# A change to a kernel

A Trainium2 kernel in raw Bass. Each change is traced through the code before it is run; then its result is given, and at the end why.

## The inputs

From the reference program:

~~~python
kernel_name = 'mk_macaron_d1_jaxref_r4_484ca6'
~~~

The reference program's inputs, by name, type and shape:

~~~text
L0_attn_x: float32 [32, 512, 256]
L0_attn_Wq: float32 [256, 256]
L0_attn_Wk: float32 [256, 256]
L0_attn_Wv: float32 [256, 256]
L0_attn_Wf: float32 [256, 256]
L0_attn_g_norm_w: float32 [64]
L0_attn_Wo: float32 [256, 256]
L0_ffn_m1: float32 [256, 64]
L0_ffn_m2: float32 [64, 16, 64]
L0_ffn_mb: float32 [16, 64]
L0_ffn_w1: float32 [256, 16, 64]
L0_ffn_w2: float32 [64, 16, 256]
L0_ffn_b2: float32 [256]
~~~

## The kernel

This version passes the check below. Parts that the changes do not touch are left out, as marked.

~~~python
from contextlib import ExitStack
import concourse.bass as bass
from concourse import mybir
P = 128
class Tile:
    def __init__(self, n0, base, tiles, i=None, unroll=2):
        self.n = n0 if i is None else i * unroll + n0
        self.row = self.n - base
        self.slot = n0 % 2
# ... lines 10 to 15 stand in the diff
        return not isinstance(self.n, int) or 0 <= self.n - lag < self.last
def after(eng, sem, tile, lag=0):
    if tile.has(lag):
        eng.wait_ge(sem, tile.n + (1 - lag))
def after_dma(eng, sems, tile, lag=0):
    if tile.has(lag):
# ... lines 22 to 28 stand in the diff
    high = max(o for _, o, _ in stages)
    def step(s, i=None):
        for stage, offset, extra in stages:
            if i is not None or 0 <= s + offset < tiles + extra:
                stage(Tile(base + s + offset, base, tiles, i, unroll))
    start = -(-(longest_lag - low) // unroll) * unroll
    trips = max((tiles - high - start) // unroll, 0)
    for s in range(-high, start):
        step(s)
    if trips:
        with eng.Fori(0, trips) as i:
            for s in range(unroll):
                step(start + s, i)
    for s in range(start + trips * unroll, tiles - low):
        step(s)
def build(nc, a, out, tiles, d_model, d_ff, d2, d_low, heads):
    f32, f16, bf16 = mybir.dt.float32, mybir.dt.float16, mybir.dt.bfloat16
# ... lines 46 to 48 left out
    KD = d_model // P
    KF = d_ff // P
    GROUPS = d_ff // d2
    BANK = 512
    EPS = 1e-5
    S_LOW = 64.0
    S_UP = 64.0
    S_DOWN = 16.0
    FFN_SCALE = 0.5 / (S_UP * S_DOWN)
# ... lines 58 to 60 left out
    HD = d_model // heads
    PAIRS = d_model // P
    CHUNKS = 4
    GATE = 1.0 / 8.0
    QK_SCALE = float(HD) ** -0.5
    MIDDLE = P // 2
    ctx = ExitStack()
    with ctx:
        def sb(name, shape, dt=f32):
            return ctx.enter_context(nc.sbuf_tensor(name, shape, dt))
        def sem(name):
            return ctx.enter_context(nc.semaphore(name))
        def pair(name):
            return [sem(f"{name}0"), sem(f"{name}1")]
        def four(name):
            return [sem(f"{name}{r}") for r in range(4)]
        def psum(scope, name, cols, dt=f32):
            return scope.enter_context(nc.psum_tensor(name, [P, cols], dt))
        ident16 = sb("ident16", [P, P], f16)
        far_ident = sb("far_ident", [P, P], bf16)
        w1_hl = sb("w1_hl", [P, 2, KD, d_ff], f16)
# ... lines 82 to 91 left out
        wqkfv_hl = sb("wqkfv_hl", [P, 2, KD, 4 * d_model], f16)
# ... lines 93 to 104 left out
        loaded = {n: sem(f"loaded_{n}") for n in names + ["b2", "wqkfv", "wo", "g"]}
        mb_rows_placed = sem("mb_rows_placed")
        ident_zeroed, ident_made = sem("ident_zeroed"), sem("ident_made")
        far_zeroed = sem("far_zeroed")
        consts_set = sem("consts_set")
        highs_made, lows_made = sem("highs_made"), sem("lows_made")
        mb_chain = sem("mb_chain")
        masks_zeroed, masks_made, wo_scaled = sem("masks_zeroed"), sem("masks_made"), sem("wo_scaled")
        with ExitStack() as staging:
            def st(name, shape, dt=f32):
                return staging.enter_context(nc.sbuf_tensor(name, shape, dt))
# ... lines 116 to 128 left out
            with nc.Block() as block:
                @block.sync
                def _(sp):
# ... lines 132 to 138 left out
                    sp.dma_start(mb_f[:, :], a["mb"].rearrange("(a x) y -> a (x y)", a=1)).then_inc(loaded["mb"], 16)
# ... lines 140 to 203 left out
                def _(act):
                    nc.scalar.preload_act_table_set("natural_log_exp_and_others")
                    act.wait_ge(loaded["m1"], 32)
                    nc.scalar.activation(m1_hl[:, 0], m1_f[:, :, :], ACT.Copy, scale=S_LOW).then_inc(highs_made, 1)
                    act.wait_ge(loaded["m2"], 32)
                    nc.scalar.activation(m2_high2[:, :], m2_f[:, :], ACT.Copy, scale=S_LOW).then_inc(highs_made, 1)
                    act.wait_ge(loaded["w1"], 16)
                    nc.scalar.activation(w1_hl[:, 0], w1_f[:, :, :], ACT.Copy, scale=S_UP).then_inc(highs_made, 1)
                    act.wait_ge(loaded["w2"], 32)
                    nc.scalar.activation(w2_hl[:, 0], w2_f[:, :, :], ACT.Copy, scale=S_DOWN).then_inc(highs_made, 1)
                    act.wait_ge(loaded["b2"], 16)
                    nc.scalar.activation(half_b2[:, :], b2_f[:, :], ACT.Copy, scale=0.5).then_inc(highs_made, 1)
                    act.wait_ge(loaded["wqkfv"], 64)
                    nc.scalar.activation(wqkfv_hl[:, 0], wqkfv_f[:, :, :, :].rearrange("p k n d -> p k (n d)"),
                                         ACT.Copy, scale=S_ATT).then_inc(highs_made, 1)
                    act.wait_ge(wo_scaled, 1)
                    nc.scalar.activation(wo_hl[:, 0], wo_f[:, :, :], ACT.Copy, scale=S_ATT).then_inc(highs_made, 1)
# ... lines 221 to 259 left out
        class Norm:
            def __init__(self, tag, x):
# ... lines 262 to 267 left out
                self.xn_hl = sb(f"{tag}_xn_hl", [P, 2, 2, d_model], f16)
                self.xT_hl = sb(f"{tag}_xT_hl", [P, 4, 2, KD, P], f16)
                self.loaded = pair(f"{tag}_x_loaded")
                self.stats_made, self.moments_made = sem(f"{tag}_stats_made"), sem(f"{tag}_moments_made")
# ... lines 272 to 278 stand in the diff
            def stats(self, dve, t, made=None):
                after(dve, self.centred, t, lag=2)
                after(dve, self.var_eps_made, t, lag=2)
                if made is None:
                    after_dma(dve, self.loaded, t)
                else:
                    after(dve, made, t)
                nc.vector.bn_stats(self.stats_sb[:, t.slot], self.x[:, t.slot]).then_inc(self.stats_made, 1)
# ... lines 287 to 290 left out
            def centre(self, pool, t):
# ... lines 292 to 297 left out
                                        ALU.pow).then_inc(self.rstd_made, 1)
                nc.gpsimd.tensor_tensor(self.xc[:, t.slot], self.x[:, t.slot],
                                        self.moments[:, t.slot, 0:1].broadcast_to([P, d_model]), ALU.subtract
                                        ).then_inc(self.centred, 1)
# ... lines 302 to 308 stand in the diff
                after(dve, self.high_made, t)
# ... lines 310 to 327 stand in the diff
                for lp, rp in ((0, 0), (0, 1), (1, 0)):
                    last = nc.tensor.matmul(dst, left(lp, k), right(rp, k), start=(k == 0 and lp == rp),
                                            stop=(k == blocks - 1 and lp == 1))
            return last
        def ffn_phase(src, dst, base, projected=None):
            src_t = src.rearrange("(t p) d -> t p d", p=P)
# ... lines 334 to 355 stand in the diff
                qkvf_stored = pair("qkvf_stored")
            low_hl = fb("low_hl", [P, 2, P], f16)
            runmax = fb("runmax", [P, d_ff])
            unpicked = fb("unpicked", [P, 2, d_ff], bf16)
            midT_hl = fb("midT_hl", [P, 2, 2, KF, P], f16)
            with nc.Block() as block:
                @block.sync
                def _(sp):
                    def load_residual(t):
                        after(sp, out_made, t, lag=2)
                        sp.dma_start(x_res[:, t.slot], src_t[t.row]).then_inc(res_loaded[t.slot], 16)
                    def store(t):
                        after(sp, out_made, t)
# ... lines 369 to 374 stand in the diff
                        stages += [(store_projected, -6)]
                    pipeline(sp, stages, tiles, base, UNROLL, LONGEST_LAG)
                    if projected is not None:
                        for s in range(2):
                            sp.wait_ge(qkvf_stored[s], 16 * tiles // 2)
                    for s in range(2):
                        sp.wait_ge(out_stored[s], 16 * (base + tiles) // 2)
                @block.gpsimd
                def _(pool):
# ... lines 384 to 387 left out
                    stages = [(add_bias, -1), (lambda t: norm.centre(pool, t), 5)]
                    if projected is not None:
                        stages += [(lambda t: norm2.centre(pool, t), -2)]
                    pipeline(pool, stages, tiles, base, UNROLL, LONGEST_LAG)
                @block.scalar
                def _(act):
# ... lines 394 to 400 stand in the diff
                        after(act, logits_done, t, lag=2)
# ... lines 402 to 429 stand in the diff
                    groups = runmax[:, :].rearrange("p (g d) -> p g d", g=GROUPS)
                    def first_max(t):
                        after(dve, logits_done, t)
                        nc.vector.tensor_tensor_scan(runmax[:, :], restart[:, :], logits_ps[:, :], FLOOR,
                                                     ALU.add, ALU.max).then_inc(runmax_made, 1)
                    def reached(t):
# ... lines 436 to 439 left out
                    def reject(t):
                        after(dve, step_made, t)
                        after(dve, mid_picked, t, lag=2)
                        nc.vector.tensor_tensor(
                            unpicked[:, t.slot].rearrange("p (g d) -> p g d", g=GROUPS),
                            step[:, :, 0:d2], step[:, :, 1:d2 + 1],
# ... lines 446 to 452 stand in the diff
                        after(dve, low_high_made, t)
                        nc.vector.tensor_tensor(low_hl[d_low:P, t.slot], low_ps[d_low:P, :],
                                                low_hl[d_low:P, t.slot], ALU.subtract).then_inc(low_low_made, 1)
                    def finish(t):
                        after(dve, res_done, t)
                        after(dve, res_biased, t)
                        after_dma(dve, out_stored, t, lag=2)
# ... lines 460 to 476 stand in the diff
                    def mask_logits(t):
                        after(pe, low_low_made, t)
                        after(pe, low_h1_made, t)
                        after(pe, runmax_made, t, lag=1)
                        for c in range(2):
                            cols = slice(c * BANK, (c + 1) * BANK)
                            nc.tensor.matmul(logits_ps[:, cols], low_hl[:, t.slot], m2_high2[:, cols],
                                             start=True, stop=False)
                            last = nc.tensor.matmul(logits_ps[:, cols], low_h1[:, t.slot], m2_low_mb[:, cols],
# ... lines 486 to 497 stand in the diff
                    def pick(t):
# ... lines 499 to 547 stand in the diff
            dst_t = dst.rearrange("(t p) d -> t p d", p=P)
            base, UNROLL, LONGEST_LAG = 0, 4, 6
            D = d_model
# ... lines 551 to 564 stand in the diff
            qkv = fb("qkv", [P, 4, 3, D])
            gate = fb("gate", [P, 4, D])
            absgate = fb("absgate", [P, 2, D])
# ... lines 568 to 575 left out
            decay_col = fb("decay_col", [P, 4, PAIRS])
            St = fb("St", [P, 4, D])
            kT_StT = fb("kT_StT", [P, 4, 2, PAIRS, P])
            PtT = fb("PtT", [P, 2, PAIRS, P])
            masked = fb("masked", [P, 2, 2, 2, PAIRS * P])
            logit = fb("logit", [P, 2, D])
# ... lines 582 to 588 left out
            o_raw = fb("o_raw", [P, 2, D])
# ... lines 590 to 598 left out
            S = {n: sem(n) for n in (
# ... lines 600 to 608 left out
            def heads_of(ap):
                return ap.rearrange("p (h m) -> p h m", h=heads)
            def pairs_of(ap):
                return ap.rearrange("p (a c) -> p a c", a=PAIRS)
# ... lines 613 to 616 left out
            def after_chunk(eng, sem, t, counted, lag=0):
                chunk = (t.chunk - lag) % CHUNKS
                if chunk in counted and t.has(lag):
                    seq = t.seq + (t.chunk - lag) // CHUNKS
                    eng.wait_ge(sem, seq * len(counted) + chunk - counted[0] + 1)
            def after_last_chunk(eng, sem, t, counted, lag):
                if (t.chunk - lag) % CHUNKS not in counted:
                    lag += 1
                after_chunk(eng, sem, t, counted, lag)
            with nc.Block() as block:
                @block.sync
                def _(sp):
                    def load_gate(t):
                        after(sp, S["gate_logsig"], t, lag=4)
                        sp.dma_start(gate[:, t.ring], projected[t.row, :, 3]).then_inc(gate_loaded[t.ring], 16)
                    def load_qkv(t):
                        after(sp, S["o_done"], t, lag=4)
                        sp.dma_start(qkv[:, t.ring], projected[t.row, :, 0:3]).then_inc(qkv_loaded[t.ring], 16)
                    def load_residual(t):
                        after(sp, S["att_res_added"], t, lag=2)
                        sp.dma_start(x_res[:, t.slot], src_t[t.row]).then_inc(res_loaded[t.slot], 16)
                    def store(t):
                        after(sp, S["att_res_added"], t)
                        sp.dma_start(dst_t[t.row], x_out[:, t.slot]).then_inc(out_stored[t.slot], 16)
                    pipeline(sp, [(load_residual, -3), (load_qkv, 2), (load_gate, 6), (store, -4)],
                             tiles, base, UNROLL, LONGEST_LAG)
                    for s in range(2):
                        sp.wait_ge(out_stored[s], 16 * tiles // 2)
# ... lines 645 to 679 left out
                def _(act):
                    nc.scalar.preload_act_table_set("natural_log_exp_and_others")
                    def gate_abs(t):
                        after_ring_dma(act, gate_loaded, t)
                        nc.scalar.activation(absgate[:, t.slot], gate[:, t.ring], ACT.Abs
                                             ).then_inc(S["gate_abs"], 1)
                    def gate_softplus(t):
# ... lines 687 to 702 left out
                    def exp_sums(t):
# ... lines 704 to 708 left out
                        nc.scalar.activation(expG[:, t.ring], G_ps, ACT.Exp).then_inc(S["expG_made"], 1)
                        if t.chunk:
                            after_chunk(act, S["decay_own_made"], t, LATER, lag=4)
                            nc.scalar.activation(decay_rows[:, t.ring], decay_ps, ACT.Exp
# ... lines 713 to 719 stand in the diff
                        after(act, S["B_done"], t, lag=4)
                        nc.scalar.activation(kT_StT[:, t.ring],
                                             bank_T[:, :].rearrange("p (n a t) -> p n a t", n=2, a=PAIRS),
                                             ACT.Copy).then_inc(S["T_made"], 1)
                    def softmax_exp(t):
# ... lines 725 to 727 left out
                        for h in range(heads):
                            cols = slice(h * HD, (h + 1) * HD)
                            last = nc.scalar.activation(prob[:, t.slot, cols], logit[:, t.slot, cols], ACT.Exp,
                                                        bias=minus_top[:, t.slot, h:h + 1],
                                                        accum_out=total[:, t.slot, h:h + 1])
                        last.then_inc(S["prob_made"], 1)
                    def evacuate_PtT(t):
                        after(act, S["PtT_done"], t)
                        after(act, S["o_done"], t, lag=2)
                        nc.scalar.activation(PtT[:, t.slot], pairs_of(PtT_ps), ACT.Copy).then_inc(S["PtT_made"], 1)
                    def square(t):
# ... lines 739 to 742 left out
                    def o_high(t):
                        after(act, S["o_norm_made"], t)
                        after(act, S["oT_done"], t, lag=2)
                        nc.scalar.activation(o_hl[:, t.slot, 0], o_norm[:, t.slot], ACT.Copy
                                             ).then_inc(S["o_high_made"], 1)
                    def evacuate_oT(t):
# ... lines 749 to 756 stand in the diff
                def _(dve):
                    def gate_logsig(t):
                        after(dve, S["gate_ln"], t)
                        after(dve, S["gate_low"], t, lag=2)
                        after(dve, S["keep_made"], t, lag=2)
                        nc.vector.scalar_tensor_tensor(logsig[:, t.slot], gate[:, t.ring], 0.0, lnone[:, t.slot],
                                                       ALU.min, ALU.subtract).then_inc(S["gate_logsig"], 1)
# ... lines 764 to 770 left out
                    def mask_AB(t):
                        has_A, has_B = t.has(0), t.has(2)
                        which = slice(0 if has_A else 1, 2 if has_B else 1)
# ... lines 774 to 778 left out
                        nc.vector.tensor_tensor(
                            masked[:, t.slot, :, which].rearrange("p z b (a t) -> p z (b a) t", a=PAIRS),
                            pair_ps[:, :, which].rearrange("p z b (a t) -> p z (b a) t", a=PAIRS),
                            causal[:, :].rearrange("p (z b t) -> p z b t", z=1, b=1
                                                   ).broadcast_to([P, 2, count * PAIRS, P]),
                            ALU.mult).then_inc(S["AB_masked"], 1)
                    def scale_logits(t):
# ... lines 786 to 792 stand in the diff
                        nc.vector.tensor_reduce(minus_top[:, t.slot], heads_of(logit[:, t.slot]), AX.X, ALU.max,
                                                negate=True).then_inc(S["minus_top_made"], 1)
                    def invert_totals(t):
# ... lines 796 to 798 left out
                    def add_states(t):
# ... lines 800 to 810 left out
                    def decay_Hk(t):
                        if t.chunk:
# ... lines 813 to 815 left out
                            nc.vector.tensor_tensor(state[:, t.slot, 0], state_sum[:, 0],
                                                    pairs_of(decay_own[:, t.ring]), ALU.mult
                                                    ).then_inc(S["Hk_made"], 1)
                    def decay_Hv(t):
                        if t.chunk:
# ... lines 821 to 823 left out
                            for a in range(PAIRS):
                                last = nc.vector.scalar_tensor_tensor(
                                    state[:, t.slot, 1, a], state_sum[:, 1, a], decay_col[:, t.ring, a:a + 1],
                                    own_head[:, :], ALU.mult, ALU.mult)
                            last.then_inc(S["Hv_made"], 1)
                    def divide_o(t):
# ... lines 830 to 836 stand in the diff
                        after(dve, S["o_sq_made"], t)
                        nc.vector.tensor_reduce(o_sum[:, t.slot], heads_of(o_sq[:, t.slot]), AX.X, ALU.add
                                                ).then_inc(S["o_sum_made"], 1)
                    def o_low(t):
# ... lines 841 to 843 left out
                    def finish(t):
                        after(dve, S["proj_done"], t)
                        after_dma(dve, res_loaded, t)
                        after_dma(dve, out_stored, t, lag=2)
                        nc.vector.scalar_tensor_tensor(x_out[:, t.slot], out_ps, HD ** 0.5 / S_ATT,
# ... lines 849 to 855 stand in the diff
                def _(pe):
                    def transpose_kSt(t):
                        after_ring_dma(pe, qkv_loaded, t)
                        after(pe, S["St_made"], t)
                        after(pe, S["T_made"], t, lag=1)
                        for n, rows in enumerate((qkv[:, t.ring, 1], St[:, t.ring])):
                            for a in range(PAIRS):
                                at = (n * PAIRS + a) * P
                                last = nc.tensor.transpose(bank_T[:, at:at + P], rows[:, a * P:(a + 1) * P],
                                                           ident32[:, :])
                        last.then_inc(S["T_done"], 1)
                    def head_products(which, left, right, done):
                        for z in range(2):
                            rows = slice(z * HD, (z + 1) * HD)
                            for a in range(PAIRS):
                                last = nc.tensor.matmul(pair_ps[:, z, which, a * P:(a + 1) * P],
                                                        left(rows, a), right(rows, a), start=True, stop=True)
                        last.then_inc(done, 1)
                    def products_A(t):
# ... lines 875 to 877 left out
                        head_products(0, lambda r, a: kT_StT[r, t.ring, 0, a], lambda r, a: qT[r, a], S["A_done"])
                    def products_B(t):
                        after(pe, S["PtT_made"], t)
# ... lines 881 to 908 stand in the diff
                            after_last_chunk(pe, S["state_sum_made"], t, EARLIER, lag=1)
                            k, v = qkv[:, t.ring, 1], qkv[:, t.ring, 2]
                            for n, (left, right) in enumerate(((k, St[:, t.ring]), (St[:, t.ring], v))):
                                for a in range(PAIRS):
                                    cols = slice(a * P, (a + 1) * P)
                                    at = (n * PAIRS + a) * P
                                    last = nc.tensor.matmul(bank_state[:, at:at + P], left[:, cols], right[:, cols],
                                                            start=True, stop=True)
                            last.then_inc(S["update_done"], 1)
                    def log_gate_sums(t):
# ... lines 919 to 923 left out
                        for part in range(2):
                            last = nc.tensor.matmul(G_ps, ramp16[:, :], now[:, part],
                                                    start=(part == 0), stop=(part == 1))
                        if t.chunk:
                            terms = [(late16, past), (early16, now)]
                            for n, (ones, gates) in enumerate(terms):
                                for part in range(2):
                                    last = nc.tensor.matmul(decay_ps, ones[:, :], gates[:, part],
# ... lines 932 to 943 stand in the diff
                            last.then_inc(S["decay_col_done"], 1)
# ... lines 945 to 951 stand in the diff
                                last = nc.tensor.transpose(oT_ps[:, at:at + P], o_hl[:, t.slot, part, k * P:(k + 1) * P],
                                                           ident16[:, :])
                        last.then_inc(S["oT_done"], 1)
                    def project_out(t):
# ... lines 956 to 958 left out
                        three(out_ps, lambda p, k: oT[:, t.slot, p, k], lambda p, k: wo_hl[:, p, k],
                              KD).then_inc(S["proj_done"], 1)
                    def transpose_Pt(t):
                        after(pe, S["Pt_made"], t)
                        after(pe, S["att_res_added"], t, lag=4)
                        for a in range(PAIRS):
# ... lines 965 to 972 stand in the diff
        norm = Norm("ffn", x_in)
        norm2 = Norm("att", x_out)
        res_loaded, out_stored = pair("res_loaded"), pair("out_stored")
        low_done, low_high_made = sem("low_done"), sem("low_high_made")
        low_h1_made, low_low_made = sem("low_h1_made"), sem("low_low_made")
        logits_done, runmax_made, step_made = sem("logits_done"), sem("runmax_made"), sem("step_made")
        unpicked_made, mid_picked = sem("unpicked_made"), sem("mid_picked")
        mid_high_made, mid_low_made = sem("mid_high_made"), sem("mid_low_made")
        res_done, res_biased, out_made = sem("res_done"), sem("res_biased"), sem("out_made")
        x1 = nc.dram_tensor("x1", [tiles * P, d_model], f32, kind="Internal").ap()
        x2 = nc.dram_tensor("x2", [tiles * P, d_model], f32, kind="Internal").ap()
        projected = nc.dram_tensor("projected", [tiles, P, 4, d_model], f32, kind="Internal").ap()
# ... lines 985 to 992 left out
def kernel(**inputs):
# ... lines 994 to 1006 left out
    tokens, d_model = arrays["in_L0_attn_x"].shape
# ... lines 1008 to 1013 left out
~~~

## The check

Each version is built for the chip and then run in the instruction-level simulator with its race detector on. The run must end, and the outputs must be finite and agree with the reference within bounds. A version can fail by a data race, a semaphore race, a deadlock, NaN or inf, wrong values, a read of memory that it has not written, or a refusal by the build. The simulator fills memory that was never written with NaN and refuses most reads of bytes that still belong to an earlier tile. The race detector takes semaphore waits and drains, with what follows from them, as order. Queue order serves between TensorE's matmuls and transposes, except in the row-tile case below; on another engine it does not order a compute instruction's write after an earlier compute instruction's read, whatever the distance. It also counts as data races, when nothing orders them, two engines on one PSUM bank and 32-partition quadrant, reads included; two matmuls from different row tiles of one tiling mode into one bank and quadrant; and two Pool instructions in which different Q7 cores both read or both write the same 16 partitions, the cores being counted from each operand's start partition. A wait on an engine's compute instruction covers its earlier compute instructions. Most reads of SBUF or PSUM bytes last written under another tensor's name are refused, padding included.

## Change 1, to the kernel above

~~~diff
--- before.py
+++ after.py
@@ -10,6 +10,7 @@
         self.half = n0 // 2 if i is None else i * (unroll // 2) + n0 // 2
         self.ring = n0 % 4
         self.chunk = (n0 - base) % 4
+        self.quarter = n0 // 4 if i is None else i * (unroll // 4) + n0 // 4
         self.seq = (n0 - base) // 4 if i is None else i * (unroll // 4) + (n0 - base) // 4
         self.last = base + tiles
     def has(self, lag):
@@ -22,7 +23,8 @@
         eng.wait_ge(sems[tile.slot], tile.half * 16 + 16 * (1 - lag // 2))
 def after_ring_dma(eng, sems, tile, lag=0):
     if tile.has(lag):
-        eng.wait_ge(sems[tile.ring], tile.seq * 16 + 16 * (1 - lag // 4))
+        back, ring = divmod(tile.ring - lag, 4)
+        eng.wait_ge(sems[ring], tile.quarter * 16 + 16 * (1 + back))
 def pipeline(eng, stages, tiles, base, unroll, longest_lag):
     stages = [(*entry, 0)[:3] for entry in stages]
     low = min(o for _, o, _ in stages)
@@ -272,7 +274,7 @@
                 self.var_eps_made, self.rstd_made = sem(f"{tag}_var_eps_made"), sem(f"{tag}_rstd_made")
                 self.centred = sem(f"{tag}_centred")
                 self.high_made, self.low_made = sem(f"{tag}_xn_high_made"), sem(f"{tag}_xn_low_made")
-                self.xT_done, self.xT_made = sem(f"{tag}_xT_done"), sem(f"{tag}_xT_made")
+                self.xT_turned = four(f"{tag}_xT_turned")
             def load(self, sp, t, src_t):
                 after(sp, self.centred, t, lag=2)
                 sp.dma_start(self.x[:, t.slot], src_t[t.row]).then_inc(self.loaded[t.slot], 16)
@@ -302,7 +304,7 @@
             def high(self, act, t):
                 after(act, self.rstd_made, t)
                 after(act, self.centred, t)
-                after(act, self.xT_done, t, lag=2)
+                after_ring_dma(act, self.xT_turned, t, lag=2)
                 nc.scalar.activation(self.xn_hl[:, t.slot, 0], self.xc[:, t.slot], ACT.Copy,
                                      scale=self.rstd[:, t.slot]).then_inc(self.high_made, 1)
             def low(self, dve, t):
@@ -310,18 +312,13 @@
                 nc.vector.scalar_tensor_tensor(self.xn_hl[:, t.slot, 1], self.xc[:, t.slot], self.rstd[:, t.slot],
                                                self.xn_hl[:, t.slot, 0], ALU.mult,
                                                ALU.subtract).then_inc(self.low_made, 1)
-            def transpose(self, pe, t, xT_ps):
-                after(pe, self.low_made, t)
-                after(pe, self.xT_made, t, lag=1)
-                for part in range(2):
-                    for k in range(KD):
-                        at = (part * KD + k) * P
-                        last = nc.tensor.transpose(xT_ps[:, at:at + P],
-                                                   self.xn_hl[:, t.slot, part, k * P:(k + 1) * P], ident16[:, :])
-                last.then_inc(self.xT_done, 1)
-            def evacuate(self, act, t, xT_ps):
-                after(act, self.xT_done, t)
-                nc.scalar.activation(self.xT_hl[:, t.ring], xT_ps, ACT.Copy).then_inc(self.xT_made, 1)
+            def ready_to_turn(self, act, t, read):
+                after(act, self.low_made, t)
+                after(act, read, t, lag=4)
+            def turn(self, act, t):
+                act.dma_start_transpose(self.xT_hl[:, t.ring].rearrange("p n k t -> p (n k) t"),
+                                        self.xn_hl[:, t.slot].rearrange("p n d -> p (n d)")
+                                        ).then_inc(self.xT_turned[t.ring], 16)
         def three(dst, left, right, blocks):
             last = None
             for k in range(blocks):
@@ -334,22 +331,20 @@
             dst_t = dst.rearrange("(t p) d -> t p d", p=P)
             UNROLL, LONGEST_LAG = 8, 4
             D = d_model
-            MIDS = 1 if projected is not None else 2
             scope = ExitStack()
             def fb(name, shape, dt=f32):
                 return scope.enter_context(nc.sbuf_tensor(f"{name}_{base}", shape, dt))
             logits_ps = psum(scope, f"logits_ps_{base}", 2 * BANK)
-            mid_ps = [psum(scope, f"mid_ps{s}_{base}", 2 * BANK) for s in range(MIDS)]
-            front_ps = psum(scope, f"front_ps_{base}", BANK)
-            res_ps = psum(scope, f"res_ps_{base}", BANK)
-            xT_ps = front_ps[:, 0:BANK // 2].bitcast(f16)
-            low_ps = front_ps[:, BANK // 2:BANK // 2 + P]
+            mid_ps = [psum(scope, f"mid_ps{s}_{base}", 2 * BANK) for s in range(2)]
+            res_bank = psum(scope, f"res_bank_{base}", BANK)
+            res_ps = res_bank[:, 0:D]
             PER_BANK = BANK // P
-            x1T_ps = res_ps[:, BANK // 2:BANK].bitcast(f16)
             xT_hl = norm.xT_hl
-            if projected is not None:
-                qk_ps = psum(scope, "qk_ps", BANK)
-                vf_ps = psum(scope, "vf_ps", BANK)
+            if projected is None:
+                low_ps = psum(scope, f"low_ps_{base}", BANK)[:, 0:P]
+            else:
+                low_ps = res_bank[:, D:D + P]
+                qkvf_ps = psum(scope, "qkvf_ps", BANK)
                 qkvf_out = scope.enter_context(nc.sbuf_tensor("qkvf_out", [P, 2, 4, D], f32))
                 qk_projected, vf_projected = sem("qk_projected"), sem("vf_projected")
                 swish_made, vf_scaled = sem("swish_made"), sem("vf_scaled")
@@ -369,6 +364,7 @@
                         sp.dma_start(dst_t[t.row], x_out[:, t.slot]).then_inc(out_stored[t.slot], 16)
                     def store_projected(t):
                         after(sp, vf_scaled, t)
+                        after(sp, swish_made, t)
                         sp.dma_start(projected[t.row], qkvf_out[:, t.slot]).then_inc(qkvf_stored[t.slot], 16)
                     stages = [(lambda t: norm.load(sp, t, src_t), 6), (load_residual, 0), (store, -2)]
                     if projected is not None:
@@ -394,7 +390,7 @@
                     def mid_high(t):
                         after(act, mid_picked, t)
                         after(act, res_done, t, lag=2)
-                        nc.scalar.activation(midT_hl[:, t.slot, 0], mid_ps[t.slot % MIDS][:, :], ACT.Relu
+                        nc.scalar.activation(midT_hl[:, t.slot, 0], mid_ps[t.slot][:, :], ACT.Relu
                                              ).then_inc(mid_high_made, 1)
                     def low_high(t):
                         after(act, low_done, t)
@@ -402,28 +398,25 @@
                         nc.scalar.activation(low_hl[:, t.slot], low_ps, ACT.Copy).then_inc(low_high_made, 1)
                         nc.scalar.activation(low_h1[0:d_low, t.slot], low_ps[0:d_low, :],
                                              ACT.Copy).then_inc(low_h1_made, 1)
-                    def evacuate_xT(t):
-                        after(act, mid_picked, t, lag=4)
-                        norm.evacuate(act, t, xT_ps)
-                    def evacuate_x1T(t):
-                        after(act, vf_projected, t, lag=4)
-                        norm2.evacuate(act, t, x1T_ps)
                     def swish(t):
                         after(act, qk_projected, t)
-                        after_dma(act, qkvf_stored, t, lag=2)
-                        nc.scalar.activation(qkvf_out[:, t.slot, 0:2], qk_ps[:, :].rearrange("p (n d) -> p n d", n=2),
+                        nc.scalar.activation(qkvf_out[:, t.slot, 0:2], qkvf_ps[:, :].rearrange("p (n d) -> p n d", n=2),
                                              ACT.Silu, scale=1.0 / S_ATT).then_inc(swish_made, 1)
                     def scale_vf(t):
                         after(act, vf_projected, t)
-                        nc.scalar.activation(qkvf_out[:, t.slot, 2:4], vf_ps[:, :].rearrange("p (n d) -> p n d", n=2),
+                        after_dma(act, qkvf_stored, t, lag=2)
+                        nc.scalar.activation(qkvf_out[:, t.slot, 2:4], qkvf_ps[:, :].rearrange("p (n d) -> p n d", n=2),
                                              ACT.Copy, scale=1.0 / S_ATT).then_inc(vf_scaled, 1)
                     high = (lambda t: norm.high(act, t), 4)
+                    ready = (lambda t: norm.ready_to_turn(act, t, mid_picked), 3)
+                    turn = (lambda t: norm.turn(act, t), 3)
                     if projected is not None:
                         nc.scalar.preload_act_table_set("silu_and_others")
-                        stages = [high, (lambda t: norm2.high(act, t), -3), (low_high, 2), (mid_high, 0),
-                                  (evacuate_xT, 3), (evacuate_x1T, -4), (swish, -5), (scale_vf, -5)]
+                        stages = [high, (lambda t: norm2.ready_to_turn(act, t, qk_projected), -4),
+                                  (lambda t: norm2.high(act, t), -3), (lambda t: norm2.turn(act, t), -4),
+                                  ready, (mid_high, 0), (scale_vf, -5), (low_high, 2), turn, (swish, -5)]
                     else:
-                        stages = [high, (low_high, 2), (mid_high, 0), (evacuate_xT, 3)]
+                        stages = [high, (low_high, 2), ready, (mid_high, 0), turn]
                     pipeline(act, stages, tiles, base, UNROLL, LONGEST_LAG)
                 @block.vector
                 def _(dve):
@@ -446,7 +439,7 @@
                             ALU.is_ge).then_inc(unpicked_made, 1)
                     def mid_low(t):
                         after(dve, mid_high_made, t)
-                        nc.vector.scalar_tensor_tensor(midT_hl[:, t.slot, 1], mid_ps[t.slot % MIDS][:, :], 0.0,
+                        nc.vector.scalar_tensor_tensor(midT_hl[:, t.slot, 1], mid_ps[t.slot][:, :], 0.0,
                                                        midT_hl[:, t.slot, 0], ALU.max,
                                                        ALU.subtract).then_inc(mid_low_made, 1)
                     def low_low(t):
@@ -460,17 +453,22 @@
                         if projected is not None:
                             after(dve, norm2.centred, t, lag=2)
                         nc.vector.scalar_tensor_tensor(x_out[:, t.slot],
-                                                       res_ps[:, 0:d_model], FFN_SCALE,
+                                                       res_ps, FFN_SCALE,
                                                        x_res[:, t.slot], ALU.mult, ALU.add).then_inc(out_made, 1)
+                    def low_of_x1(t):
+                        after(dve, norm.stats_made, t, lag=-8)
+                        after(dve, norm2.stats_made, t, lag=-1)
+                        norm2.low(dve, t)
                     stages = [(finish, -2), (lambda t: norm.stats(dve, t), 5), (low_low, 2), (first_max, 1),
                               (reached, 1), (lambda t: norm.aggregate(dve, t), 5),
                               (lambda t: norm.low(dve, t), 4), (reject, 1), (mid_low, 0)]
                     if projected is not None:
-                        stages = [(finish, -2), (lambda t: norm.stats(dve, t), 5), (low_low, 2),
-                                  (lambda t: norm2.stats(dve, t, out_made), -2), (first_max, 1), (reached, 1),
+                        stages = [(finish, -2), (lambda t: norm.stats(dve, t), 5),
+                                  (lambda t: norm2.stats(dve, t, out_made), -2),
+                                  (low_of_x1, -3),
                                   (lambda t: norm.aggregate(dve, t), 5), (lambda t: norm2.aggregate(dve, t), -2),
-                                  (lambda t: norm2.low(dve, t), -3), (lambda t: norm.low(dve, t), 4),
-                                  (reject, 1), (mid_low, 0)]
+                                  (lambda t: norm.low(dve, t), 4), (mid_low, 0), (low_low, 2), (first_max, 1),
+                                  (reached, 1), (reject, 1)]
                     pipeline(dve, stages, tiles, base, UNROLL, LONGEST_LAG)
                 @block.tensor
                 def _(pe):
@@ -486,12 +484,12 @@
                                                     start=False, stop=True)
                         last.then_inc(logits_done, 1)
                     def up(t):
-                        after(pe, mid_low_made, t, lag=MIDS)
+                        after(pe, mid_low_made, t, lag=2)
                         for c in range(KF):
                             cols = slice(c * P, (c + 1) * P)
                             for k in range(KD):
                                 for wp, xp in ((0, 0), (0, 1), (1, 0)):
-                                    nc.tensor.matmul(mid_ps[t.slot % MIDS][:, cols], w1_hl[:, wp, k, cols],
+                                    nc.tensor.matmul(mid_ps[t.slot][:, cols], w1_hl[:, wp, k, cols],
                                                      xT_hl[:, t.ring, xp, k],
                                                      start=(c % PER_BANK == 0 and k == 0 and wp == xp),
                                                      stop=False, skip_group_check=True)
@@ -499,49 +497,47 @@
                         after(pe, unpicked_made, t)
                         for c in range(KF):
                             cols = slice(c * P, (c + 1) * P)
-                            last = nc.tensor.matmul(mid_ps[t.slot % MIDS][:, cols], unpicked[:, t.slot, cols],
+                            last = nc.tensor.matmul(mid_ps[t.slot][:, cols], unpicked[:, t.slot, cols],
                                                     far_ident[:, :], start=False, stop=True,
                                                     skip_group_check=True)
                         last.then_inc(mid_picked, 1)
                     def low_rank(t):
-                        after(pe, norm.xT_made, t)
+                        after_ring_dma(pe, norm.xT_turned, t)
                         after(pe, low_low_made, t, lag=1)
                         after(pe, low_h1_made, t, lag=1)
+                        if projected is not None:
+                            after(pe, out_made, t, lag=4)
                         three(low_ps, lambda p, k: m1_hl[:, p, k], lambda p, k: xT_hl[:, t.ring, p, k],
                               KD).then_inc(low_done, 1)
                     def down(t):
                         after(pe, mid_low_made, t)
                         after(pe, out_made, t, lag=1)
                         if projected is not None:
-                            after(pe, norm2.xT_made, t, lag=3)
-                        three(res_ps[:, 0:d_model],
+                            after(pe, low_h1_made, t, lag=-3)
+                            after(pe, low_low_made, t, lag=-3)
+                        three(res_ps,
                               lambda p, k: midT_hl[:, t.slot, p, k], lambda p, k: w2_hl[:, p, k],
                               KF).then_inc(res_done, 1)
-                    def transpose_x(t):
-                        after(pe, low_h1_made, t, lag=1)
-                        after(pe, low_low_made, t, lag=1)
-                        norm.transpose(pe, t, xT_ps)
-                    def transpose_x1(t):
-                        after(pe, out_made, t, lag=-2)
-                        norm2.transpose(pe, t, x1T_ps)
                     def project_qk(t):
-                        after(pe, norm2.xT_made, t)
-                        after(pe, swish_made, t, lag=1)
+                        after(pe, vf_scaled, t)
                         x1T = norm2.xT_hl
                         for a in range(PAIRS):
                             cols = slice(a * P, (a + 1) * P)
-                            three(qk_ps[:, cols], lambda p, k: wqkfv_hl[:, p, k, cols],
+                            three(qkvf_ps[:, cols], lambda p, k: wqkfv_hl[:, p, k, cols],
                                   lambda p, k: x1T[:, t.ring, p, k], KD)
-                        three(qk_ps[:, D:2 * D], lambda p, k: x1T[:, t.ring, p, k],
+                        three(qkvf_ps[:, D:2 * D], lambda p, k: x1T[:, t.ring, p, k],
                               lambda p, k: wqkfv_hl[:, p, k, D:2 * D], KD).then_inc(qk_projected, 1)
                     def project_vf(t):
-                        after(pe, vf_scaled, t, lag=1)
-                        three(vf_ps[:, :], lambda p, k: norm2.xT_hl[:, t.ring, p, k],
+                        after_ring_dma(pe, norm2.xT_turned, t)
+                        after(pe, swish_made, t, lag=1)
+                        three(qkvf_ps[:, :], lambda p, k: norm2.xT_hl[:, t.ring, p, k],
                               lambda p, k: wqkfv_hl[:, p, k, 2 * D:4 * D], KD).then_inc(vf_projected, 1)
-                    stages = [(mask_logits, 1), (low_rank, 2), (up, 0), (pick, 0), (transpose_x, 3)]
                     if projected is not None:
-                        stages += [(transpose_x1, -4), (project_qk, -5), (project_vf, -5)]
-                    pipeline(pe, stages + [(down, -1)], tiles, base, UNROLL, LONGEST_LAG)
+                        stages = [(up, 0), (pick, 0), (project_vf, -5), (low_rank, 2), (mask_logits, 1),
+                                  (project_qk, -5), (down, -1)]
+                    else:
+                        stages = [(mask_logits, 1), (low_rank, 2), (up, 0), (pick, 0), (down, -1)]
+                    pipeline(pe, stages, tiles, base, UNROLL, LONGEST_LAG)
             scope.close()
         def attention_phase(src, projected, dst):
             src_t = src.rearrange("(t p) d -> t p d", p=P)
@@ -551,14 +547,15 @@
             scope = ExitStack()
             def fb(name, shape, dt=f32):
                 return scope.enter_context(nc.sbuf_tensor(name, shape, dt))
-            bank_rows = psum(scope, "bank_rows", BANK)
+            bank_logits = psum(scope, "bank_logits", BANK)
             bank_pair = psum(scope, "bank_pair", 2 * BANK)
             bank_T = psum(scope, "bank_T", BANK)
             bank_state = psum(scope, "bank_state", BANK)
             bank_G = psum(scope, "bank_G", BANK)
-            bank_16 = psum(scope, "bank_16", BANK)
+            bank_o = psum(scope, "bank_o", BANK)
             bank_ends = psum(scope, "bank_ends", BANK)
-            oT_ps = bank_16[:, 0:BANK].bitcast(f16)[:, 0:2 * D]
+            L_ps, col_ps = bank_logits[:, 0:D], bank_logits[:, D:D + PAIRS]
+            o_ps, oT_ps = bank_o[:, 0:D], bank_o[:, D:2 * D].bitcast(f16)
             out_ps, PtT_ps = bank_ends[:, 0:D], bank_ends[:, D:2 * D]
             G_ps, decay_ps = bank_G[:, 0:D], bank_G[:, D:2 * D]
             pair_ps = bank_pair[:, :].rearrange("p (z b c) -> p z b c", z=2, b=2)
@@ -713,7 +710,7 @@
                                                  ).then_inc(S["decay_rows_made"], 1)
                             after_chunk(act, S["decay_col_done"], t, LATER)
                             after_chunk(act, S["Hv_made"], t, LATER, lag=4)
-                            nc.scalar.activation(decay_col[:, t.ring], bank_16[:, 0:PAIRS], ACT.Exp
+                            nc.scalar.activation(decay_col[:, t.ring], col_ps, ACT.Exp
                                                  ).then_inc(S["decay_col_made"], 1)
                     def evacuate_T(t):
                         after(act, S["T_done"], t)
@@ -749,8 +746,8 @@
                         after(act, S["oT_done"], t)
                         after(act, S["proj_done"], t, lag=2)
                         nc.scalar.activation(oT[:, t.slot], oT_ps, ACT.Copy).then_inc(S["oT_made"], 1)
-                    pipeline(act, [(gate_abs, 4), (evacuate_PtT, -1), (square, -2), (gate_softplus, 4),
-                                   (evacuate_T, 1), (softmax_exp, 0), (o_high, -2), (evacuate_oT, -3),
+                    pipeline(act, [(evacuate_PtT, -1), (evacuate_T, 1), (square, -2), (gate_abs, 4),
+                                   (gate_softplus, 4), (softmax_exp, 0), (o_high, -2), (evacuate_oT, -3),
                                    (gate_high, 4), (exp_sums, 2)],
                              tiles, base, UNROLL, LONGEST_LAG)
                 @block.vector
@@ -786,7 +783,7 @@
                         after(dve, S["L_done"], t)
                         after(dve, S["expG_made"], t)
                         after(dve, S["prob_made"], t, lag=2)
-                        nc.vector.scalar_tensor_tensor(logit[:, t.slot], bank_rows[:, 0:D], QK_SCALE,
+                        nc.vector.scalar_tensor_tensor(logit[:, t.slot], L_ps, QK_SCALE,
                                                        expG[:, t.ring], ALU.mult, ALU.mult
                                                        ).then_inc(S["logit_made"], 1)
                         after(dve, S["logit_made"], t)
@@ -830,7 +827,7 @@
                         after(dve, S["o_done"], t)
                         after(dve, S["inv_total_made"], t)
                         after(dve, S["o_norm_made"], t, lag=2)
-                        nc.vector.tensor_tensor(heads_of(o_raw[:, t.slot]), heads_of(bank_rows[:, 0:D]),
+                        nc.vector.tensor_tensor(heads_of(o_raw[:, t.slot]), heads_of(o_ps),
                                                 per_head(inv_total[:, t.slot]), ALU.mult
                                                 ).then_inc(S["o_raw_made"], 1)
                     def sum_squares(t):
@@ -849,7 +846,7 @@
                                                        x_res[:, t.slot], ALU.mult, ALU.add
                                                        ).then_inc(S["att_res_added"], 1)
                     pipeline(dve, [(divide_o, -2), (decay_Hv, 0), (sum_squares, -2), (scale_logits, 0),
-                                   (gate_logsig, 4), (add_states, 0), (decay_Hk, 1), (mask_AB, 1, 2), (o_low, -2),
+                                   (gate_logsig, 4), (mask_AB, 1, 2), (add_states, 0), (decay_Hk, 1), (o_low, -2),
                                    (invert_totals, 0), (finish, -4), (make_St, 2)],
                              tiles, base, UNROLL, LONGEST_LAG)
                 @block.tensor
@@ -881,28 +878,30 @@
                         pe.wait_ge(S["AB_masked"], t.n + 2)
                         head_products(1, lambda r, a: kT_StT[r, t.ring, 1, a], lambda r, a: PtT[r, t.slot, a],
                                       S["B_done"])
-                    def with_state(t, left, which, made, inner, right, done):
+                    def with_state(t, dst, left, which, made, inner, right, done):
                         after_chunk(pe, made, t, LATER)
                         for a in range(PAIRS):
                             if t.chunk:
-                                nc.tensor.matmul(bank_rows[:, a * P:(a + 1) * P], left[:, a],
+                                nc.tensor.matmul(dst[:, a * P:(a + 1) * P], left[:, a],
                                                  state[:, t.slot, which, a], start=True, stop=True)
                             for z in range(2):
                                 at = a * P + z * HD
-                                last = nc.tensor.matmul(bank_rows[:, at:at + HD], inner[:, z, a * P:(a + 1) * P],
+                                last = nc.tensor.matmul(dst[:, at:at + HD], inner[:, z, a * P:(a + 1) * P],
                                                         right[:, at:at + HD], start=(t.chunk == 0),
                                                         stop=True,
                                                         skip_group_check=True)
                         last.then_inc(done, 1)
                     def logits(t):
                         after(pe, S["AB_masked"], t)
-                        after(pe, S["o_raw_made"], t, lag=2)
-                        with_state(t, pairs_of(qkv[:, t.ring, 0]), 0, S["Hk_made"], masked[:, t.slot, :, 0],
+                        after_last_chunk(pe, S["decay_col_made"], t, LATER, lag=-1)
+                        after(pe, S["logit_made"], t, lag=1)
+                        with_state(t, L_ps, pairs_of(qkv[:, t.ring, 0]), 0, S["Hk_made"], masked[:, t.slot, :, 0],
                                    St[:, t.ring], S["L_done"])
                     def read_out(t):
                         pe.wait_ge(S["AB_masked"], t.n + 3)
-                        after(pe, S["logit_made"], t, lag=-1)
-                        with_state(t, PtT[:, t.slot], 1, S["Hv_made"], masked[:, t.slot, :, 1],
+                        after(pe, S["o_raw_made"], t, lag=1)
+                        after(pe, S["oT_made"], t, lag=2)
+                        with_state(t, o_ps, PtT[:, t.slot], 1, S["Hv_made"], masked[:, t.slot, :, 1],
                                    qkv[:, t.ring, 2], S["o_done"])
                     def update_states(t):
                         if t.chunk < CHUNKS - 1:
@@ -932,12 +931,12 @@
                                                             start=(n == 0 and part == 0), stop=(n == 1 and part == 1))
                         last.then_inc(S["G_done"], 1)
                         if t.chunk:
-                            after(pe, S["oT_made"], t, lag=5)
+                            after(pe, S["logit_made"], t, lag=2)
                             after_last_chunk(pe, S["decay_col_made"], t, LATER, lag=1)
                             for a in range(PAIRS):
                                 for n, (ones, gates) in enumerate(terms):
                                     for part in range(2):
-                                        last = nc.tensor.matmul(bank_16[:, a:a + 1],
+                                        last = nc.tensor.matmul(col_ps[:, a:a + 1],
                                                                 gates[:, part, a * P:(a + 1) * P], ones[:, 0:1],
                                                                 start=(n == 0 and part == 0),
                                                                 stop=(n == 1 and part == 1))
@@ -945,7 +944,7 @@
                     def transpose_o(t):
                         after(pe, S["o_low_made"], t)
                         after(pe, S["oT_made"], t, lag=1)
-                        after_last_chunk(pe, S["decay_col_made"], t, LATER, lag=-4)
+                        after(pe, S["o_raw_made"], t, lag=-1)
                         for part in range(2):
                             for k in range(KD):
                                 at = (part * KD + k) * P
@@ -965,8 +964,8 @@
                             last = nc.tensor.transpose(PtT_ps[:, a * P:(a + 1) * P], Pt[:, t.slot, a * P:(a + 1) * P],
                                                        ident32[:, :])
                         last.then_inc(S["PtT_done"], 1)
-                    pipeline(pe, [(logits, 0), (transpose_kSt, 1), (transpose_o, -3), (update_states, 0),
-                                  (products_A, 1), (products_B, -1), (log_gate_sums, 2), (project_out, -4),
+                    pipeline(pe, [(transpose_kSt, 1), (logits, 0), (transpose_o, -3), (products_A, 1),
+                                  (products_B, -1), (update_states, 0), (log_gate_sums, 2), (project_out, -4),
                                   (read_out, -1), (transpose_Pt, 0)],
                              tiles, base, UNROLL, LONGEST_LAG)
             scope.close()
~~~

### Trace

1. Hunks in order.
- `quarter` is added. `after_ring_dma` now uses `divmod(tile.ring - lag, 4)`.
- `xT_done`/`xT_made` become four semaphores, `xT_turned`. PE transposes and their evacuation become `act.dma_start_transpose`.
- FFN PSUM: `mid_ps` is always two pairs of banks. `low_ps` has its own bank, or columns 256:384 of `res_bank` when `projected` is given. `qkvf_ps` replaces two banks.
- `store_projected` gains a `swish_made` wait. `swish` and `scale_vf` are changed.
- ACT, DVE and PE stage orders and waits change.
- Attention PSUM: `bank_logits` holds L and `col_ps`; `bank_o` holds o and oT. Waits in `logits`, `read_out`, `log_gate_sums` and `transpose_o` change, and three stage lists are reordered.

2. Ring wait arithmetic. For n=4, lag 2: `divmod(0-2,4)` = (-1, 2), so the wait is `xT_turned[2] >= 1*16+0` = 16, which is tile 2. For n=6: (0,0), `xT_turned[0] >= 32`, tile 4, correct. Inside Fori, `i * (unroll // 4) + n0 // 4` is n//4. The second FFN phase continues n from base=tiles, and `quarter` counts from zero as the semaphore does. In attention base is 0, so quarter equals seq. Lag 4 gives the old value.

3. DMA transpose operands. The source is [128, 512] f16 and the destination [128, 4, 128] f16 in SBUF, at 128 partitions. The Trainium skill requires a 2-byte dtype, an SP/ACT issuer, an SBUF destination and a multiple of 16 partitions; all hold. Both norms issue from ACT, which is one stream, so the warning about two streams does not apply. The (n k) block order is that of the removed `at = (part * KD + k) * P`. The Trainium skill does not say how the builder maps a 3-D output; this stays a small doubt.

4. Is the DMA source ready and protected? `ready_to_turn` waits `low_made` (t), and `low` waited `high_made` (t), so both halves are complete. `high(t)` waits the full 16 of turn t-2, and `low(t)` inherits that through `high_made`. Destination: turn t waits `mid_picked` (t-4), after `up(t-4)` and `low_rank(t-4)` on PE. norm2 waits `qk_projected` (t-4), issued after `project_vf(t-4)`. PE reads follow `after_ring_dma` in `low_rank` and `project_vf`; `up(t)` comes two steps after `low_rank(t)`. A second increment on one ring semaphore follows a PE wait for the first, so increments do not mix.

5. FFN banks: 2 logits + 4 mid + res + low or qkvf = 8, exactly full. Can ACT/DVE reads of `low_ps` meet res traffic in phase 1? At step s, `low_rank(s+2)` waits `out_made` for s-2, so `finish(s-2)` has read res. `down(s-1)` waits `low_h1_made` and `low_low_made` for s+2. At step 1, `down(0)` waits tile 3, issued at that step. At the end, `down(tiles-4)` waits tile tiles-1; later ones need nothing. Each matmul group in `res_bank` is contiguous, so a start there clears no open group.

6. `qkvf_ps`: `project_vf(t)` waits `swish_made` (t-1); `scale_vf` waits `vf_projected`; `project_qk` waits `vf_scaled` (t); `swish` waits `qk_projected`. This closes a ring of single ownership. `qkvf_out`: the `qkvf_stored` t-2 wait now sits in `scale_vf`, ahead of `swish(t)` on the same ACT sequencer. The store waits both writers.

7. FFN deadlock at middle step s. PE: up(s), pick(s), vf(s-5), low_rank(s+2), mask(s+1), qk(s-5), down(s-1). ACT: high(s+4), ready2(s-4), high2(s-3), turn2(s-4), ready(s+3), mid_high(s), scale_vf(s-5), low_high(s+2), turn(s+3), swish(s-5). DVE `mid_low(s)` needs mid_high(s), which needs pick(s) and `low_made(s+3)` from step s-1. `low_low(s+2)` needs low_high(s+2), after scale_vf(s-5), after vf(s-5), which PE issues before low_rank. `qkvf_stored` (s-7) was issued at step s-1. `down` then has its inputs. No cycle.

8. `low_of_x1`: at tile s-3, lag -8 names stats of s+5 and lag -1 names stats2 of s-2; both are earlier in the same DVE step. In Fori s+5 < tiles since high is 5. `step` rewritten by `reached` after `reject` of the previous step: lines 436-439 are unseen, but in the reordered projected phase `norm2.stats` waits `out_made` (s-2), issued after that reject, which covers it. Phase 2 order on DVE is unchanged.

9. Attention banks: 1+2+1+1+1+1+1 = 8. oT is 256 f32 columns = 512 f16, equal to 2*KD*P. `bank_logits`: `logits(s)` waits `decay_col_made` for s+1 (for chunk 3 it falls back to s) and `logit_made` s-1. For t=0 the value is 0*3+1-1+1 = 1, tile 1. `log_gate_sums(s+2)` writes `col_ps` after `logit_made` (s) and the last decay_col. So DVE's L read and ACT's column read never meet.

10. `bank_o`: `transpose_o(s-3)` waits `o_raw_made` (s-2), the last o written; `read_out(s-1)` waits `o_raw_made` (s-2) and `oT_made` (s-3), the last transpose. For t = tiles-2 the wait names tiles-1; for tiles-1, `o_low_made` implies it. ACT and DVE reads are separated. The transpose clears bank bits, but `read_out` starts its own groups.

11. Attention deadlock at step s. `log_gate_sums(s+2)` waits DVE scale_logits(s), behind divide_o(s-2), Hv(s) and sum_squares(s-2). The last needs ACT square(s-2), behind PtT(s-1) and T(s+1). `transpose_kSt(s+1)` is now first on PE, so T completes. logits(s) needs exp_sums(s+1) of step s-1. mask_AB(s+1) needs products A(s+1), B(s-1), now before `update_states`; `add_states(s)` follows it on DVE. read_out's ACT evacuate_oT(s-3) follows softmax_exp(s), fed by scale_logits(s). No loop.

12. Reordering hazards on one engine. `state_sum` rewritten after the Hv read: `after(dve, S["logit_made"], t)` in scale_logits follows decay_Hv(s) and covers it. `masked` rewrite: the awaited product of step s covers logits and read_out of step s-1. `absgate` rewrite: evacuate_T's `T_done` wait, through `St_made`, covers the older softplus. `qkv` reload waits `o_done` t-4, after update_states(t-4). Several wait lines here (774-778, 800-810) are left out.

13. Weighing: no fault is found. The riskiest new access is the DMA transpose reading `xn_hl` and writing `xT_hl`, closed by `after(act, low_made)`, `after(act, read, t, lag=4)` and the ring wait in `high`. Residual risk lies in the builder's view of the transpose shape and in unseen DVE waits. The forecast is a pass.

Verdict before the run: it passes the check (chance of passing: 77 in 100).

### Result

The version passed the check. It also gave the right result on a Trainium2 chip.

## Why change 1 passed

A near version failed with a data race:

~~~text
RaceCondition: Single-core race (core 0)
WRITE(qkvf_out) without proper synchronization with prior op READ(qkvf_out) that updates qkvf_stored0 to 16, but this WRITE only waited on qkvf_stored0 >= 0. The prior op is SDMA packets on HWDGE queue of SP (qSPDynamicHW) engines 0,1,2,3,4,5,6,7,8,9,10,11,12,13,14,15 (#42 on engine 0).
Prior Instruction I-224 :  SP DMACopy wait:S[swish_made]>=1 out=[dt.float32@projected_set:[[1024, 128], [1, 1024]]] in=[dt.float32@qkvf_out_set:[[2048, 128], [1, 1024]]] queue=qSPDynamicHW mode=Copy oob_is_err=True cce_op=AluOpType.bypass single_packet=False ant_dge_precooked=True  update:S[qkvf_stored0]+=16
[cut]
~~~

From that version to this one:

~~~diff
--- before.py
+++ after.py
@@ -401,9 +401,9 @@
                     def swish(t):
                         after(act, qk_projected, t)
-                        after_dma(act, qkvf_stored, t, lag=2)
                         nc.scalar.activation(qkvf_out[:, t.slot, 0:2], qkvf_ps[:, :].rearrange("p (n d) -> p n d", n=2),
                                              ACT.Silu, scale=1.0 / S_ATT).then_inc(swish_made, 1)
                     def scale_vf(t):
                         after(act, vf_projected, t)
+                        after_dma(act, qkvf_stored, t, lag=2)
                         nc.scalar.activation(qkvf_out[:, t.slot, 2:4], qkvf_ps[:, :].rearrange("p (n d) -> p n d", n=2),
                                              ACT.Copy, scale=1.0 / S_ATT).then_inc(vf_scaled, 1)
~~~

The easiest place to break is the two-slot buffer `qkvf_out`. `store_projected` reads a whole slot by DMA, and two activations write its halves. The new order puts `scale_vf` before `swish` on ACT: PE issues `project_vf(t)` first, and `project_qk` waits `after(pe, vf_scaled, t)`. So `scale_vf` is the first writer of a reused slot. In this version it holds `after_dma(act, qkvf_stored, t, lag=2)`. For tile 2 that is slot 0, half 1, value 16 + 16*(1 - 1) = 16, the full count of tile 0's store. `swish(t)` comes later on ACT, and its `qk_projected` wait follows `vf_scaled` (t), so it inherits the order. The store waits both `vf_scaled` and `swish_made`.

The near version kept the wait in `swish`, after the first write. The message names the READ by I-224, which takes `qkvf_stored0` to 16, and a WRITE that had waited only for 0. The writer is likely `scale_vf` of tile 2; the message does not name it. The rule is in the skill's DMA page: of a DMA's increment, only the full 16 shows its data landed. Once the wait moved, the run passed, on the chip too.

The trace in hindsight. The forecast was right. Step 6 decided it: it saw that the `qkvf_stored` wait "now sits in `scale_vf`, ahead of `swish(t)`" and that the store waits both writers. It gave no slot values; tile 2 waits for 16. The result settles step 3's doubt about the builder's view of the 3-D transpose output, on the chip as well. Step 12 rests partly on left-out lines, for `absgate` and `masked`. Step 13 named the transpose as the riskiest access; the near failure lay in `qkvf_out`, which step 6 had closed.

To carry over. When a change reorders two writers of a buffer slot that a DMA store reads, check that the wait for the store's full count stands before whichever writer now comes first, and that the store waits for both.
